# A change to a kernel

A Trainium2 kernel in raw Bass. Each change is traced through the code before it is run; then its result is given, and at the end why.

## The inputs

From the reference program:

~~~python
kernel_name = 'mk_xattn_ffn_d1_seqx_r4_6c2756'
~~~

The reference program's inputs, by name, type and shape:

~~~text
x: float32 [8, 256, 256]
ctx_1024: float32 [8, 256, 256]
L0_xattn_wq: float32 [256, 256]
L0_xattn_bq: float32 [256]
L0_xattn_wk: float32 [256, 256]
L0_xattn_bk: float32 [256]
L0_xattn_wv: float32 [256, 256]
L0_xattn_bv: float32 [256]
L0_ffn_wqkv: float32 [2, 256, 1536]
L0_ffn_q_scale: float32 [2, 64]
L0_ffn_k_scale: float32 [2, 64]
L0_ffn_wo: float32 [2, 512, 256]
L0_ffn_ln_g: float32 [2, 256]
L0_ffn_ln_b: float32 [2, 256]
L0_ffn_w1: float32 [2, 256, 1364]
L0_ffn_b1: float32 [2, 1364]
L0_ffn_w2: float32 [2, 682, 256]
L0_ffn_b2: float32 [2, 256]
~~~

## The kernel

This version passes the check below. Parts that the changes do not touch are left out, as marked.

~~~python
import math
from collections import namedtuple
from contextlib import ExitStack
import concourse.mybir as mybir
import numpy as np
ALU = mybir.AluOpType
ACT = mybir.ActivationFunctionType
F32 = mybir.dt.float32
F32R = mybir.dt.float32r
BF16 = mybir.dt.bfloat16
AX_X = mybir.AxisListType.X
P = 128
B, N, D = 8, 256, 256
T = N // P
KD = D // P
XH, XD = 16, D // 16
LAYERS = 2
H, HD = 8, 64
INNER = H * HD
HP = INNER // P
WINDOW = 128
HID = int(D * 4 * 2 / 3)
J = -(-HID // P)
HID_LAST = HID - (J - 1) * P
WHOLE = (J - 1) * P
HALF = P // 2
LAST = slice(HALF, HALF + HID_LAST)
VW = 32
MASKED = 1e30
BIGGEST = 3e38
GAP = 2
PAIRS_OF_TILES = 3
SLOTS = 4
X_SLOTS = 8
COLUMNS = (1, 0, 2)
EPS = 1e-5
NORM_FLOOR = 1e-12
# ... lines 38 to 60 left out
def in_slots(b):
    return np.broadcast_to(np.asarray(b).reshape(XH // 4, 4, 1, XD), (XH // 4, 4, VW // XD, XD)).reshape(XH // 4, P).T
def laid_out(inputs):
    arrays = {short: np.ascontiguousarray(inputs[name]) for short, name in INPUTS} | constants()
    columns = [in_slots(inputs["L0_xattn_bk"]), in_slots(inputs["L0_xattn_bq"]), arrays.pop("c_low"), arrays.pop("c_picks")]
    arrays["ctx"] = np.ascontiguousarray(np.swapaxes(arrays["ctx"], 1, 2))
    arrays["columns"] = np.ascontiguousarray(np.concatenate(columns, 1))
    return arrays
class Count:
    def __init__(self, sem, keys, by=1):
        self.sem, self.by = sem, by
        self.number = {key: i + 1 for i, key in enumerate(keys)}
    def of(self, *key):
        return self.sem, self.number.get(key, 0) * self.by
Kept = namedtuple("Kept", "ident mhalf floor eps unread zero_row yn table b1 b2 ln mask wqkv wo w1 w2 ident_in y_in table_ready small_in weights_in high low set_up base")
PIECES = ("k", "q", "v", "wo", "w1", "w2")
JOBS = LAYERS * B
def kept_tiles(nc, ctx):
    def sb(name, shape, dt):
        return ctx.enter_context(nc.sbuf_tensor("r_" + name, shape, dt))
    def sem(name):
        return ctx.enter_context(nc.semaphore("r_" + name))
    ident = sb("ident", [P, P], F32)
# ... lines 84 to 87 left out
    zero_row = sb("zero_row", [1, P], F32)
    yn = sb("yn", [P, 2, T, D], F32)
    table = sb("table", [P, LAYERS, 2, 2, T, HD], F32)
    b1 = sb("b1", [P, LAYERS, 2, J], F32)
    b2 = sb("b2", [P, LAYERS, D], F32)
    ln = sb("ln", [P, LAYERS, 2, KD], F32)
    mask = sb("mask", [P, PAIRS_OF_TILES * P], F32)
    def weights(name, shape):
        both = [sb(name + s, shape, F32R) for s in ("hi", "lo")]
        landing = nc.alloc_sbuf_tensor_at("r_" + name + "_landing", shape, F32, offset=nc.sbuf_base - 4 * shape[1] * shape[2])
        return both + [landing]
# ... lines 99 to 107 left out
def parts_of(kept, piece):
    if piece in "kqv":
        c = COLUMNS["kqv".index(piece)]
        return [[w[:, :, c * INNER:(c + 1) * INNER]] for w in kept.wqkv]
    if piece == "wo":
        return [[w[:, :, :]] for w in kept.wo]
    if piece == "w1":
        return [[w[:, :, 0:2 * WHOLE + HID_LAST], w[:, :, 2 * WHOLE + HALF:2 * WHOLE + HALF + HID_LAST]] for w in kept.w1]
    return [[w[:, 0:J - 1], w[0:HID_LAST, J - 1]] for w in kept.w2]
def fetch(engine, io, kept, piece, l):
    if piece in "kqv":
        c = COLUMNS["kqv".index(piece)]
        sources = [io["wqkv"][l].rearrange("(k p) n -> p k n", p=P)[:, :, c * INNER:(c + 1) * INNER]]
    elif piece == "wo":
        sources = [io[piece][l].rearrange("(k p) n -> p k n", p=P)]
    elif piece == "w1":
        source, landing = io["w1"][l].rearrange("(k p) n -> p k n", p=P), kept.w1[2]
        for c in range(2):
            engine.dma_start(landing[:, :, c * WHOLE:(c + 1) * WHOLE],
                             source[:, :, c * HID:c * HID + WHOLE]).then_inc(kept.weights_in["w1"].sem, 16)
            engine.dma_start(landing[:, :, 2 * WHOLE + c * HALF:2 * WHOLE + c * HALF + HID_LAST],
                             source[:, :, c * HID + WHOLE:(c + 1) * HID]).then_inc(kept.weights_in["w1"].sem, 16)
        return
    else:
        sources = [io["w2"][l, 0:(J - 1) * P].rearrange("(k p) n -> p k n", p=P), io["w2"][l, (J - 1) * P:HID]]
    for to, source in zip(parts_of(kept, piece)[2], sources):
        engine.dma_start(to, source).then_inc(kept.weights_in[piece].sem, 16)
def take_high(act, kept, piece, l):
    act.wait_ge(*kept.weights_in[piece].of(l))
    for to, _, landed in zip(*parts_of(kept, piece)):
        done = act.activation(to, landed, ACT.Copy)
    done.then_inc(kept.high[piece].sem, 1)
def take_low(pool, kept, piece, l):
    pool.wait_ge(*kept.high[piece].of(l))
    for taken, to, landed in zip(*parts_of(kept, piece)):
        done = pool.tensor_tensor(to, landed, taken.bitcast(F32), ALU.subtract)
    done.then_inc(kept.low[piece].sem, 1)
def load_vectors(sp, io, kept, turns, scale):
# ... lines 146 to 150 left out
    for l in range(LAYERS):
        for c, name in enumerate(("k_scale", "q_scale")):
            src = io[name][l]
            sp.dma_start(scale[:, l, c, 0], src.partition_broadcast(P)).then_inc(done, 16)
            sp.dma_start(scale[:, l, c, 1, 0:half], src[half:HD].partition_broadcast(P)).then_inc(done, 16)
            sp.dma_start(scale[:, l, c, 1, half:HD], src[0:half].partition_broadcast(P)).then_inc(done, 16)
        for c in range(2):
            src = io["b1"][l][c * HID:(c + 1) * HID]
# ... lines 159 to 161 left out
            sp.dma_start(kept.b1[LAST, l, c, J - 1:J], src[m:HID].rearrange("(p j) -> p j", j=1),
                         allow_slow_non_contiguous=True).then_inc(done, 16)
        sp.dma_start(kept.b2[:, l], io["b2"][l].partition_broadcast(P)).then_inc(done, 16)
        for c, name in enumerate(("ln_g", "ln_b")):
            sp.dma_start(kept.ln[:, l, c], io[name][l].rearrange("(k p) -> p k", p=P),
                         allow_slow_non_contiguous=True).then_inc(done, 16)
VECTORS = 5 + LAYERS * 13
CROSS = {
# ... lines 170 to 183 left out
LAYER = {
# ... lines 185 to 218 left out
SEAM = {'PE': (197, 1, 3), 'ACT': (102, 1, 1, 1, 1), 'DVE': (150, 1, 3), 'POOL': (46, 1, 1)}
def samples(engine):
    listed = [(stage, k + ahead, g) for k in range(-3, B + 2) for stage, ahead, g in CROSS[engine] if 0 <= k + ahead < B]
    if engine == "PE":
        listed.remove(("keys", 0, 0))
        listed.insert(listed.index(("turn_x", 0, 0)), ("keys", 0, 0))
    if engine == "DVE":
        listed.insert(listed.index(("low_x", 0, 0)), ("low_ctx", 0, 0))
    if engine == "POOL":
        listed.remove(("low_ctx", 0, 0))
    return listed
def jobs(engine):
    first = [("clear", 0, 0)] if engine == "POOL" else []
    return first + [(stage, k + ahead, g) for k in range(-4, JOBS + 4) for stage, ahead, g in LAYER[engine] if 0 <= k + ahead < JOBS]
def merged(engine):
    of = [[(0,) + item for item in (samples(engine) if engine in CROSS else [])], [(1,) + item for item in jobs(engine)]]
    listed = []
    for i, n in enumerate(SEAM.get(engine, ())):
        listed += of[i % 2][:n]
        del of[i % 2][:n]
    return listed + of[0] + of[1]
CROSS_RINGS = {"other": (0, 1, 2, 3, 4, 5, 6), "scores": (0, 1, 2, 3, 4, 5, 6), "sums": (7,)}
PER_MAX = 2
def cross_units(stage, s, g):
    if stage in ("keys", "queries", "values", "turn_x", "turn_max", "turn_out"):
        return [("other", (stage, s, g))]
    if stage == "max":
        return [("other", (stage, s, h)) for h in range(PER_MAX * g, PER_MAX * (g + 1))]
    if stage == "scores":
        return [("scores", (stage, s, h)) for h in range(4 * g, 4 * g + 4)]
    return [("sums", (stage, s, g // 2))] if stage == "sum" and g % 2 == 0 else []
LAYER_RINGS = dict.fromkeys(("turn_y", "project", "turn_qk", "scores", "turn_probs", "values", "output", "turn_h", "hidden"), (0, 1, 2, 3, 4, 5, 6)) | {"down": (7,)}
def layer_units(stage, j, g):
    if stage in ("turn_y", "project", "turn_qk", "turn_probs", "turn_h", "hidden"):
        return [(stage, (stage, j, g))]
    if stage == "scores":
        return [(stage, (stage, j, 2 * g)), (stage, (stage, j, 2 * g + 1))]
    if stage == "values" and g % 2 == 0:
        return [(stage, (stage, j, g // 2))]
    return [(stage, (stage, j, 0))] if stage in ("output", "down") and g == 0 else []
# ... lines 259 to 262 left out
        occupant, turn = {}, {}
# ... lines 264 to 272 left out
    def tile(self, phase, unit):
        return self.psum[self.units[phase, unit][0]]
    def wait_emptied(self, pe, phase, unit):
        occupied = self.units[phase, unit][1]
        if occupied:
            of, (stage, n, g) = occupied
            pe.wait_ge(*self.readers[of][stage](n, g))
def cross_attention(nc, io, dram, kept, banks, ctx):
    GROUPS = XH // 4
    def did(order, stage):
        return [(s, g) for name, s, g in samples(order) if name == stage]
    def heads(order, stage, count):
        return [(s, h) for s, g in did(order, stage) for h in range(count * g, count * (g + 1))]
    def sb(name, shape, dt):
        return ctx.enter_context(nc.sbuf_tensor("x_" + name, shape, dt))
    def sem(name):
        return ctx.enter_context(nc.semaphore("x_" + name))
    def count(name, keys, by=1):
        return Count(sem(name), keys, by)
    ident, ident_in = kept.ident, kept.ident_in
# ... lines 293 to 312 left out
    x1 = sb("x1", [P, 2, T, D], F32)
# ... lines 314 to 321 left out
    stats = sb("stats", [P, 2, 2, T, 6], F32)
    mv = sb("mv", [P, 2, 2, T, 2], F32)
# ... lines 324 to 326 left out
    rstd = sb("rstd", [P, 2, 2, T], F32)
# ... lines 328 to 340 left out
    x_in, xres_in, c_in, x1_out, y_out = [[count(f"{name}{b}", [(s,) for s in everyone if s % 2 == b], 16) for b in range(2)]
                                          for name in ("x_in", "xres_in", "c_in", "x1_out", "y_out")]
# ... lines 343 to 366 left out
    def bank(*unit):
        return banks.tile(0, unit)
    def full(*unit):
        return filled[banks.units[0, unit][0]].of(*unit)
    def fills(*unit):
        return filled[banks.units[0, unit][0]].sem
    def wait_for(engine, signal):
        if signal[1] > 0:
            engine.wait_ge(*signal)
    def wait_emptied(pe, *unit):
        banks.wait_emptied(pe, 0, unit)
    def ctx_split(s):
        return (lo_ctx_first, 1) if s == 0 else lo_ctx.of(s, 0)
    last = B - 1
# ... lines 381 to 387 left out
    def sync(sp):
        def load_x(s):
            if s < B:
                wait_for(sp, norm_ready[0].of(s - 2, 0))
                sp.dma_start(xin[:, s % 2], io["x"][s].rearrange("(t p) d -> p t d", p=P)).then_inc(x_in[s % 2].sem, 16)
        def load_ctx(s):
            if s < B:
                if s >= 2:
                    sp.wait_ge(*ctx_split(s - 2))
                sp.dma_start(cin[:, s % 2], io["ctx"][s].rearrange("(k p) n -> p k n", p=P)).then_inc(c_in[s % 2].sem, 16)
        def load_residual(s):
            if s < B:
                wait_for(sp, x1_ready.of(s - 2, T - 1))
                sp.dma_start(xres[:, s % 2], io["x"][s].rearrange("(t p) d -> p t d", p=P)).then_inc(xres_in[s % 2].sem, 16)
        def store(s):
            sp.wait_ge(*x1_ready.of(s, T - 1))
            sp.dma_start(dram["x1"][s].rearrange("(t p) d -> p t d", p=P), x1[:, s % 2]).then_inc(x1_out[s % 2].sem, 16)
            sp.wait_ge(*norm_ready[1].of(s, 0))
            sp.dma_start(dram["y"][s].rearrange("(t p) d -> p t d", p=P), y[:, s % 2]).then_inc(y_out[s % 2].sem, 16)
        load_x(0)
        sp.dma_start(ident[:, :], io["c_ident"]).then_inc(ident_in, 16)
        load_ctx(0)
        sp.dma_start(columns[:, :], io["columns"]).then_inc(columns_in, 16)
# ... lines 411 to 417 left out
        for s in everyone:
# ... lines 419 to 426 left out
            if s == B - 2:
                sp.wait_ge(kept.table_ready, 1)
                for b in range(2):
                    sp.wait_ge(*y_out[b].of(b))
                    sp.dma_start(kept.yn[:, b], dram["y"][b].rearrange("(t p) d -> p t d", p=P)).then_inc(kept.y_in[b].sem, 16)
            if s > 0:
                store(s - 1)
        store(B - 1)
    def tensor(pe):
        pe.wait_ge(ident_in, 16)
        def turn_in(s, kind, src):
            wait_emptied(pe, kind, s, 0)
            for d in range(KD):
                for t in range(T):
                    mm = pe.transpose(bank(kind, s, 0)[:, d * N + t * P:d * N + (t + 1) * P],
                                      src[:, s % 2, t, d * P:(d + 1) * P], ident[:, :])
            mm.then_inc(fills(kind, s, 0), 1)
        def project(s, g, kind, c):
            wait_emptied(pe, kind, s, g)
            for half in range(2):
                of = slice(4 * (2 * g + half), 4 * (2 * g + half) + 4)
                for i, (at, z) in enumerate(((hi, 0), (hi, 1), (lo, 0))):
                    for d in range(KD):
                        w = wslot[z][:, c, d, of].rearrange("p h s r -> p (h s r)")
                        mm = pe.matmul(bank(kind, s, g)[:, half * N:(half + 1) * N], w, at[:, s % 2, c, d],
                                       start=(i == 0 and d == 0), stop=(i == 2 and d == KD - 1))
            mm.then_inc(fills(kind, s, g), 1)
# ... lines 454 to 547 left out
    def scalar(act):
        def load_weights(c):
            act.dma_start(wraw[:, c], io[("wk", "wq", "wv")[c]].rearrange("(k p) n -> p k n", p=P)).then_inc(weights_in[c], 16)
        def high_weights(c):
            act.wait_ge(weights_in[c], 16)
            for s in range(2):
                done = act.activation(wslot[0][:, c, :, :, s], wraw[:, c].rearrange("p k (h r) -> p k h r", r=XD), ACT.Copy)
            done.then_inc(whi_ready, 1)
# ... lines 556 to 561 left out
        def step(stage, s, g):
            b = s % 2
            if stage in ("high_ctx", "high_x"):
                i, done = (0, hi_ctx) if stage == "high_ctx" else (1, hi_x)
                if s >= 2:
                    if i == 0:
                        act.wait_ge(*full("keys", s - 2, 1))
                        act.wait_ge(*full("values", s - 2, 0))
                    else:
                        act.wait_ge(*full("queries", s - 2, 1))
                act.wait_ge(*(c_in[b].of(s) if i == 0 else full("turn_x", s, 0)))
                act.activation(hi[:, b, i], cin[:, b] if i == 0 else bank("turn_x", s, 0)[:, :].rearrange("p (k t) -> p k t", k=KD),
                               ACT.Copy).then_inc(done.sem, 1)
                if s == 0 and i == 0:
                    high_weights(1)
                    act.wait_ge(weights_in[2], 16)
                    act.activation(wv[0][:, :, :], wraw[:, 2], ACT.Copy).then_inc(whi_ready, 1)
                    act.wait_ge(columns_in, 16)
                    act.activation(sel[:, :, :], picks.unsqueeze(2).to_broadcast([P, XH, P]), ACT.Copy).then_inc(sel_cast, 1)
                    act.wait_ge(low_ready, 1)
            if stage == "high_k":
                if s >= 2:
                    act.wait_ge(*full("scores", s - 2, 8 * g + 7))
                act.wait_ge(*full("keys", s, g))
                for half in range(2):
                    c = 2 * g + half
                    done = act.activation(khi[:, b, c], bank("keys", s, g)[:, half * N:(half + 1) * N], ACT.Identity,
                                          bias=bias[:, 0, c:c + 1])
                done.then_inc(k_high.sem, 1)
            if stage == "high_q":
                wait_for(act, q_low.of(s - 1, g))
                act.wait_ge(*full("queries", s, g))
                for half in range(2):
                    c = 2 * g + half
                    done = act.activation(qlow[:, c], bank("queries", s, g)[:, half * N:(half + 1) * N], ACT.Identity,
                                          scale=low[:, 0:1], bias=low_bias[:, c:c + 1])
                done.then_inc(q_high.sem, 1)
            if stage == "low_max":
                wait_for(act, mrow_ready.of(s - 1, 0))
                act.wait_ge(*full("turn_max", s, 0))
                act.activation(mlow[:, :], bank("turn_max", s, 0)[:, 0:N], ACT.Copy, scale=low[:, 0:1]).then_inc(mlow_ready.sem, 1)
            if stage == "exp":
                wait_for(act, probs_used.of(s, g - 2) if g >= 2 else probs_used.of(s - 1, g + 2))
                for h in range(4 * g, 4 * g + 4):
                    act.wait_ge(*full("scores", s, h))
                    act.activation(probs[:, h % X_SLOTS, :], bank("scores", s, h)[:, :],
                                   ACT.Exp, scale=XD ** -0.5).then_inc(probs_ready.sem, 1)
            if stage == "copy_out":
                if s == 0 and g == 0:
                    act.wait_ge(wlo_ready, 3)
                if s >= 2:
                    act.wait_ge(*full("turn_out", s - 2, 1))
                act.wait_ge(*probs_used.of(s, 2 * g + 1))
                act.activation(oT[:, b, 2 * g:2 * g + 2], bank("sum", s, g)[:, :].rearrange("p (g t) -> p g t", g=2),
                               ACT.Copy).then_inc(oT_ready.sem, 1)
                if g == 1 and 0 < s <= len(PIECES):
                    take_high(act, kept, PIECES[s - 1], 0)
        return step
    def gpsimd(pool):
# ... lines 621 to 623 left out
        pool.memset(kept.eps[:, :], EPS).then_inc(kept.set_up, 1)
        pool.memset(kept.zero_row[:, :], 0.0).then_inc(kept.set_up, 1)
        pool.memset(eps[:, :], EPS).then_inc(set_up, 1)
        pool.memset(zeros[:, :], 0.0).then_inc(set_up, 1)
# ... lines 628 to 633 left out
        def root(s, i):
            b = s % 2
            pool.wait_ge(*var_ready[i].of(s, 0))
            pool.tensor_tensor(veps[:, b, i], mv[:, b, i, :, 1], eps[:, :], ALU.add).then_inc(eps_added[i].sem, 1)
            pool.wait_ge(*eps_added[i].of(s, 0))
            pool.tensor_tensor(rstd[:, b, i], veps[:, b, i], mhalf[:, :], ALU.pow).then_inc(rstd_ready[i].sem, 1)
        def normalise(s, i, src, dst):
            b = s % 2
            pool.tensor_tensor(dst[:, b], src[:, b], mv[:, b, i, :, 0].unsqueeze(2).to_broadcast([P, T, D]),
                               ALU.subtract).then_inc(centred[i].sem, 1)
            pool.wait_ge(*centred[i].of(s, 0))
            pool.wait_ge(*rstd_ready[i].of(s, 0))
            pool.tensor_tensor(dst[:, b], dst[:, b], rstd[:, b, i].unsqueeze(2).to_broadcast([P, T, D]),
                               ALU.mult).then_inc(norm_ready[i].sem, 1)
        def step(stage, s, g):
            b = s % 2
            if stage == "norm_in":
                root(s, 0)
                if s >= 2:
                    pool.wait_ge(*full("turn_x", s - 2, 0))
                normalise(s, 0, xin, xn)
            if stage == "low_ctx":
                pool.wait_ge(*hi_ctx.of(s, 0))
                pool.tensor_tensor(lo[:, b, 0], cin[:, b], hi[:, b, 0].bitcast(F32), ALU.subtract).then_inc(lo_ctx.sem, 1)
            if stage == "spread":
                if s >= 1:
                    pool.wait_ge(*full("turn_max", s - 1, 0))
                pool.wait_ge(*max_ready.of(s, XH - 1))
                pool.tensor_tensor(nm8[:, :, :, :], nm[:, b].unsqueeze(2).to_broadcast([P, T, 8, XH]),
                                   zeros[:, :].unsqueeze(1).unsqueeze(1).to_broadcast([P, T, 8, XH]),
                                   ALU.add).then_inc(spread.sem, 1)
            if stage == "residual":
                pool.wait_ge(*xres_in[b].of(s))
                pool.wait_ge(*att_ready.of(s, g))
                pool.tensor_tensor(x1[:, b, g], x1[:, b, g], xres[:, b, g], ALU.add).then_inc(x1_ready.sem, 1)
            if stage == "norm_out":
                root(s, 1)
                wait_for(pool, y_out[b].of(s - 2))
                normalise(s, 1, x1, y)
                if s == 0:
                    pool.wait_ge(kept.small_in, 16 * VECTORS)
                    for l in range(LAYERS):
                        for c in range(2):
                            for i in range(2):
                                last = pool.tensor_tensor(kept.table[:, l, c, i], turns[:, c, i],
                                                          scale[:, l, c, i].unsqueeze(1).to_broadcast([P, T, HD]), ALU.mult)
                    last.then_inc(kept.table_ready, 1)
                if 0 < s <= len(PIECES):
                    take_low(pool, kept, PIECES[s - 1], 0)
        return step
    def vector(dve):
        def low_weights(c):
            dve.wait_ge(whi_ready, c + 1)
            for s in range(2):
                done = dve.tensor_tensor(wslot[1][:, c, :, :, s], wraw[:, c].rearrange("p k (h r) -> p k h r", r=XD),
                                         wslot[0][:, c, :, :, s].bitcast(F32), ALU.subtract)
            done.then_inc(wlo_ready, 1)
        dve.wait_ge(set_up, 5)
        def statistics(s, i, src):
            b = s % 2
            for t in range(T):
                done = dve.bn_stats(stats[:, b, i, t], src[:, b, t])
            done.then_inc(stats_ready[i].sem, 1)
            dve.wait_ge(*stats_ready[i].of(s, 0))
            dve.tensor_copy(carrier[:, :], stats[:, b, i, :, 0])
            for t in range(T):
                done = dve.bn_aggr(mv[:, b, i, t], stats[:, b, i, t])
            done.then_inc(var_ready[i].sem, 1)
        def low_half(s, g, kind, c, high, to):
            for half in range(2):
                i = 2 * g + half
                done = dve.scalar_tensor_tensor(to[:, s % 2, i], bank(kind, s, g)[:, half * N:(half + 1) * N],
                                                bias[:, c, i:i + 1], high[:, i].bitcast(F32), ALU.add, ALU.subtract)
            return done
# ... lines 708 to 771 left out
    return {"SP": sync, "PE": tensor, "ACT": scalar, "POOL": gpsimd, "DVE": vector}, freed
def layers(nc, io, dram, out, kept, banks, freed, ctx):
    def did(order, *stages):
        return [(j, g) for name, j, g in jobs(order) if name in stages]
    TURNS = ((1, 0), (0, 0), (1, 1), (0, 1))
    at = {"next": kept.base}
    def sb(name, shape, dt):
        offset = at["next"]
        at["next"] += -(-4 * math.prod(shape[1:]) // 32) * 32
        return nc.alloc_sbuf_tensor_at("l_" + name, shape, dt, offset=offset)
    def sem(name):
        return ctx.enter_context(nc.semaphore("l_" + name))
    def count(name, keys, by=1):
        return Count(sem(name), keys, by)
    def of_half(name, done, by):
        return [count(f"{name}{b}", [(j,) for j in done if j % 2 == b], by) for b in range(2)]
    ident, yn, table, b1, b2, ln, mask = kept.ident, kept.yn, kept.table, kept.b1, kept.b2, kept.ln, kept.mask
    wqkv, wo, w1, w2 = kept.wqkv, kept.wo, kept.w1, kept.w2
    mhalf, floor, eps, unread, zero_row = kept.mhalf, kept.floor, kept.eps, kept.unread, kept.zero_row
    yT = [sb("yT" + s, [P, 2, 2 * (N + GAP)], F32R) for s in ("hi", "lo")]
    ssq = sb("ssq", [P, 2, T, 2, H], F32)
# ... lines 793 to 796 left out
    qk = sb("qk", [P, 2, 4, HP, N], F32R)
    probs = sb("probs", [P, H, PAIRS_OF_TILES * P], F32)
    nm = sb("nm", [P, 2, H, T], F32)
    total = sb("total", [P, 2, H, T], F32)
    share = sb("share", [P, 2, H, T], F32)
    stats = sb("stats", [P, 2, T, 6], F32)
    mv = sb("mv", [P, 2, T, 2], F32)
    veps = sb("veps", [P, 2, T], F32)
    carrier = sb("carrier", [P, T], F32)
    rstd = sb("rstd", [P, 2, T], F32)
    probsT = sb("probsT", [P, SLOTS, PAIRS_OF_TILES * P], F32)
    y1 = sb("y1", [P, 2, T, D], F32)
    h = sb("h", [P, 2, T, D], F32)
    x1 = sb("x1", [P, T, D], F32)
    zT = [sb("zT" + s, [P, 2, KD, N], F32R) for s in ("hi", "lo")]
    gate = sb("gate", [P, 2, N], F32)
    u = [sb("u" + s, [P, J, N], F32R) for s in ("hi", "lo")]
    uf = sb("uf", [P, 2, N], F32)
    q, k = [[qk[:, :, 2 * i + s] for s in range(2)] for i in range(2)]
    cleared, taken = sem("cleared"), sem("taken")
    filled = {i: count(f"filled{i}", keys) for i, keys in banks.filled_by[1].items()}
    yT_hi, yT_lo = count("yT_hi", did("ACT", "high_y")), count("yT_lo", did("DVE", "low_y"))
    sq_ready, ssq_sum = count("sq_ready", did("ACT", "square")), count("ssq_sum", did("DVE", "sum_squares"))
    floored, terms_ready = count("floored", did("DVE", "floor")), count("terms_ready", did("DVE", "rotate"))
    swapped, norm_ready = count("swapped", did("DVE", "rotate")), count("norm_ready", did("POOL", "power"))
# ... lines 822 to 838 left out
    out_ready = count("out_ready", [key for key in did("POOL", "add_x1") if key[0] >= B])
    shifted, y_out = of_half("shifted", range(JOBS), 5 * 16), of_half("y_out", range(B), 16)
# ... lines 841 to 849 left out
    def bank(*unit):
        return banks.tile(1, unit)
    def full(*unit):
        return filled[banks.units[1, unit][0]].of(*unit)
    def fills(*unit):
        return filled[banks.units[1, unit][0]].sem
    def wait_for(engine, signal):
        if signal[1] > 0:
            engine.wait_ge(*signal)
    def wait_emptied(pe, *unit):
        banks.wait_emptied(pe, 1, unit)
    def wait_freed(engine, what):
        for signal in freed[what]:
            engine.wait_ge(*signal)
    def halves(tile, b):
        return tile[:, b].rearrange("p (d c) -> p d c", d=2)[:, :, 0:N]
    def scaled(j):
        return bank("turn_h", j, 0)[:, :].rearrange("p (d t) -> p d t", d=KD)
    products = ((0, 0), (0, 1), (1, 0))
    def sync(sp):
        def step(stage, j, _):
            l, b = j // B, j % 2
            if stage == "load_y" and j >= 2:
                sp.wait_ge(*y1_ready.of(j - 2, 0))
                if l > 0:
                    sp.wait_ge(*y_out[b].of(j - B))
                sp.dma_start(yn[:, b], dram["y"][j].rearrange("(t p) d -> p t d", p=P)).then_inc(kept.y_in[b].sem, 16)
            if stage == "shift":
                if j == 0:
                    wait_freed(sp, "all")
                sp.wait_ge(*y1_ready.of(j, 0))
                if j >= 2:
                    sp.wait_ge(*(y_out[b].of(j - 2) if j - 2 < B else out_ready.of(j - 2, 0)))
                s = shifted[b].sem
                sp.dma_start(h[:, b, :, 0:P], y1[:, b, :, 0:P]).then_inc(s, 16)
                sp.dma_start(h[1:113, b, :, P:D], y1[0:112, b, :, P:D]).then_inc(s, 16)
                sp.dma_start(h[113:P, b, :, P:D], y1[112:P - 1, b, :, P:D]).then_inc(s, 16)
                sp.dma_start(h[0:1, b, 1, P:D], y1[P - 1:P, b, 0, P:D]).then_inc(s, 16)
                sp.dma_start(h[0:1, b, 0, P:D], zero_row[:, :]).then_inc(s, 16)
            if stage == "fetch_wo" and j == B - 1:
                sp.wait_ge(*y1_ready.of(j, 0))
                fetch(sp, io, kept, "wo", 1)
            if stage == "fetch_w2" and j == B - 1:
                sp.wait_ge(*y2_ready.of(j, 0))
                fetch(sp, io, kept, "w2", 1)
            if stage == "load_x1" and l > 0:
                wait_for(sp, out_out.of(j - 1))
                sp.dma_start(x1[:, :, :], dram["x1"][j - B].rearrange("(t p) d -> p t d", p=P)).then_inc(x1_in.sem, 16)
            if stage == "store_y" and l == 0:
                sp.wait_ge(*y2_ready.of(j, 0))
                sp.dma_start(dram["y"][B + j].rearrange("(t p) d -> p t d", p=P), h[:, b]).then_inc(y_out[b].sem, 16)
            if stage == "store_out" and l > 0:
                sp.wait_ge(*out_ready.of(j, 0))
                sp.dma_start(out[j - B].rearrange("(t p) d -> p t d", p=P), x1[:, :, :]).then_inc(out_out.sem, 16)
        return step
    def tensor(pe):
        def turn(kind, j, src):
            wait_emptied(pe, kind, j, 0)
            for d in range(KD):
                for t in range(T):
                    mm = pe.transpose(bank(kind, j, 0)[:, d * N + t * P:d * N + (t + 1) * P],
                                      src[:, j % 2, t, d * P:(d + 1) * P], ident[:, :])
            mm.then_inc(fills(kind, j, 0), 1)
        def step(stage, j, g):
            l, b = j // B, j % 2
            if stage == "turn_y":
                pe.wait_ge(*kept.y_in[b].of(j))
                turn("turn_y", j, yn)
            if stage == "project":
                t, c = g // 3, g % 3
                if g == 0:
                    if j == 0:
                        pe.wait_ge(cleared, 2)
                    pe.wait_ge(*yT_lo.of(j, 0))
                if t == 0 and j % B == 0:
                    pe.wait_ge(*kept.low["kqv"[c]].of(l))
                wait_emptied(pe, "project", j, g)
                for e, (x, w) in enumerate(products):
                    for d in range(KD):
                        at = t * P + (0 if d == 0 else N + GAP - 1)
                        mm = pe.matmul(bank("project", j, g)[:, :], yT[x][:, b, at:at + P],
                                       wqkv[w][:, d, COLUMNS[c] * INNER:(COLUMNS[c] + 1) * INNER],
                                       start=(e == 0 and d == 0), stop=(e == 2 and d == KD - 1))
                mm.then_inc(fills("project", j, g), 1)
            if stage == "turn_qk":
                c, half = TURNS[g]
                if half == 0:
                    pe.wait_ge(*(k_ready.of(j, T - 1) if c == 0 else q_sum.of(j, T - 1)))
                wait_emptied(pe, "turn_qk", j, g)
                for pr in range(2):
# ... lines 940 to 981 left out
                    if j % B == 0:
                        pe.wait_ge(*kept.low["wo"].of(l))
                    pe.wait_ge(*o_lo.of(j, 1))
                    wait_emptied(pe, "output", j, 0)
                for e, (x, w) in enumerate(products):
                    for p in range(HP):
                        mm = pe.matmul(bank("output", j, 0)[:, g * D:(g + 1) * D], k[x][:, b, p, g * P:(g + 1) * P], wo[w][:, p, :],
                                       start=(e == 0 and p == 0), stop=(e == 2 and p == HP - 1))
                if g == T - 1:
                    mm.then_inc(fills("output", j, 0), 1)
            if stage == "turn_h":
                pe.wait_ge(*h_ready.of(j, 0))
                turn("turn_h", j, h)
            if stage == "hidden":
                if g == 0:
                    if j % B == 0:
                        pe.wait_ge(*kept.low["w1"].of(l))
                    pe.wait_ge(*z_lo.of(j, 0))
                wait_emptied(pe, "hidden", j, g)
                for a in range(2 if g < J - 1 else 1):
                    for e, (w, x) in enumerate(products):
                        for d in range(KD):
                            c = a * WHOLE + g * P if g < J - 1 else 2 * WHOLE
                            mm = pe.matmul(bank("hidden", j, g)[:, a * N:(a + 1) * N], w1[w][:, d, c:c + P], zT[x][:, b, d],
                                           start=(e == 0 and d == 0), stop=(e == 2 and d == KD - 1))
                mm.then_inc(fills("hidden", j, g), 1)
            if stage == "down":
                if g == 0:
                    if j % B == 0:
                        pe.wait_ge(*kept.low["w2"].of(l))
                    wait_emptied(pe, "down", j, 0)
                pe.wait_ge(*u_lo.of(j, g))
                for t in range(T):
                    for e, (x, w) in enumerate(products):
                        mm = pe.matmul(bank("down", j, 0)[:, t * D:(t + 1) * D], u[x][:, g, t * P:(t + 1) * P], w2[w][:, g, :],
                                       start=(e == 0 and g == 0 and t == 0), stop=(e == 2 and g == J - 1), skip_group_check=True)
                mm.then_inc(u_used.sem if g < J - 1 else fills("down", j, 0), 1)
        return step
    def scalar(act):
        act.wait_ge(kept.set_up, 4)
        def step(stage, j, g):
            l, b = j // B, j % 2
            if stage == "high_y":
                if j == 0:
                    wait_freed(act, "queries")
                if j >= 2:
                    act.wait_ge(*full("project", j - 2, 5))
                act.wait_ge(*full("turn_y", j, 0))
                act.activation(halves(yT[0], b), bank("turn_y", j, 0)[:, :].rearrange("p (d t) -> p d t", d=KD),
                               ACT.Copy).then_inc(yT_hi.sem, 1)
            if stage == "square":
# ... lines 1033 to 1035 left out
                act.wait_ge(*full("project", j, 3 * t + c))
                wait_for(act, ssq_sum.of(j, g - 2) if g >= 2 else ssq_sum.of(j - 1, g + 2))
                act.activation(sq[:, c], bank("project", j, 3 * t + c)[:, :], ACT.Square).then_inc(sq_ready.sem, 1)
            if stage == "copy_v":
# ... lines 1040 to 1065 left out
            if stage == "exp":
# ... lines 1067 to 1069 left out
                for t in range(T):
                    at = slice(t * P, t * P + (t + 1) * P)
                    last = act.activation(probs[:, g, at], probs[:, g, at], ACT.Exp, scale=-1.0,
                                          bias=nm[:, b, g, t:t + 1], accum_out=total[:, b, g, t:t + 1])
                last.then_inc(exp_ready.sem, 1)
            if stage == "copy_turned":
                if j == 0 and g == 0:
                    wait_freed(act, "all")
                act.wait_ge(*full("turn_probs", j, g))
                wait_for(act, probsT_used.of(j, g // 2 - 2) if g >= 4 else probsT_used.of(j - 1, g // 2 + 2))
                act.activation(probsT[:, g % SLOTS, :], bank("turn_probs", j, g)[:, 0:PAIRS_OF_TILES * P],
                               ACT.Copy).then_inc(probsT_ready.sem, 1)
# ... lines 1082 to 1088 left out
            if stage == "gelu":
                rows, at = (slice(0, P), slice(N, 2 * N)) if g < J - 1 else (LAST, slice(0, N))
                act.wait_ge(*full("hidden", j, g))
                wait_for(act, uf_ready.of(j, g - 2) if g >= 2 else uf_ready.of(j - 1, g + J - 2))
                act.activation(gate[rows, g % 2], bank("hidden", j, g)[rows, at], ACT.Gelu,
                               bias=b1[rows, l, 1, g:g + 1]).then_inc(gate_ready.sem, 1)
            if stage == "high_u":
                r = P if g < J - 1 else HID_LAST
                if j >= 1:
                    act.wait_ge(*(u_used.of(j - 1, g) if g < J - 1 else full("down", j - 1, 0)))
                act.wait_ge(*uf_ready.of(j, g))
                act.activation(u[0][0:r, g], uf[0:r, g % 2], ACT.Copy).then_inc(u_hi.sem, 1)
        return step
    def gpsimd(pool):
        pool.wait_ge(kept.set_up, 4)
        def step(stage, j, g):
            l, b = j // B, j % 2
            if stage == "clear":
                wait_freed(pool, "queries")
                for i in range(2):
                    pool.memset(yT[i][:, :, N + GAP - 1:N + GAP].bitcast(F32), 0.0).then_inc(cleared, 1)
            if stage == "power":
                t, c = g // 2, g % 2
                pool.wait_ge(*floored.of(j, g))
                pool.tensor_tensor(rnorm[:, b, t, c], ssq[:, b, t, c], mhalf[:, :], ALU.pow).then_inc(norm_ready.sem, 1)
            if stage == "add_q":
                m = 4 * b + 2 * g + 1
                pool.wait_ge(*terms_ready.of(j, 2 * g + 1))
                pool.tensor_tensor(rot[:, m], rot[:, m], rot[:, 9], ALU.add).then_inc(q_sum.sem, 1)
            if stage == "scale_k":
                slot = rot[:, 4 * b + 2 * g].rearrange("p (h d) -> p h d", d=HD)
                pool.wait_ge(*norm_ready.of(j, 2 * g))
                pool.wait_ge(*k_sum.of(j, g))
                pool.tensor_tensor(slot, slot, rnorm[:, b, g, 0].unsqueeze(2).to_broadcast([P, H, HD]),
                                   ALU.mult).then_inc(k_ready.sem, 1)
            if stage == "divide":
                pool.wait_ge(*share_ready.of(j, g))
                for t in range(T):
                    p = probs[:, g, t * P:t * P + (t + 1) * P]
                    last = pool.tensor_tensor(p, p, share[:, b, g, t:t + 1].to_broadcast([P, (t + 1) * P]), ALU.mult)
                last.then_inc(probs_ready.sem, 1)
            if stage == "root":
                pool.wait_ge(*var_ready.of(j, 0))
                pool.tensor_tensor(veps[:, b], mv[:, b, :, 1], eps[:, :], ALU.add).then_inc(eps_added.sem, 1)
                pool.wait_ge(*eps_added.of(j, 0))
                pool.tensor_tensor(rstd[:, b], veps[:, b], mhalf[:, 0:T], ALU.pow).then_inc(rstd_ready.sem, 1)
            if stage == "add_bias":
                if j == 0:
                    wait_freed(pool, "all")
                    for i in range(2):
                        pool.memset(u[i][:, J - 1].bitcast(F32), 0.0).then_inc(cleared, 1)
                pool.wait_ge(*full("turn_h", j, 0))
                for t in range(T):
                    last = pool.tensor_tensor(h[:, b, t], y1[:, b, t], b2[:, l], ALU.add)
                last.then_inc(y1b_ready.sem, 1)
            if stage == "low_u":
                r = P if g < J - 1 else HID_LAST
                pool.wait_ge(*u_hi.of(j, g))
                pool.tensor_tensor(u[1][0:r, g], uf[0:r, g % 2], u[0][0:r, g].bitcast(F32), ALU.subtract).then_inc(u_lo.sem, 1)
            if stage == "add_x1" and l > 0:
                pool.wait_ge(*x1_in.of(j))
                pool.wait_ge(*y2_ready.of(j, 0))
                for t in range(T):
                    last = pool.tensor_tensor(x1[:, t], h[:, b, t], x1[:, t], ALU.add)
                last.then_inc(out_ready.sem, 1)
            if stage == "new_low" and j == B - 1:
                take_low(pool, kept, PIECES[g], 1)
        return step
    def vector(dve):
        dve.wait_ge(kept.set_up, 4)
        def step(stage, j, g):
            l, b = j // B, j % 2
            t, c = g // 2, g % 2
            if stage == "low_y":
                if j == 0:
                    wait_freed(dve, "queries")
                dve.wait_ge(*yT_hi.of(j, 0))
                dve.tensor_tensor(halves(yT[1], b), bank("turn_y", j, 0)[:, :].rearrange("p (d t) -> p d t", d=KD),
                                  halves(yT[0], b).bitcast(F32), ALU.subtract).then_inc(yT_lo.sem, 1)
            if stage == "sum_squares":
                dve.wait_ge(*sq_ready.of(j, g))
                dve.tensor_reduce(ssq[:, b, t, c], sq[:, c].rearrange("p (h d) -> p h d", d=HD),
                                  AX_X, ALU.add).then_inc(ssq_sum.sem, 1)
            if stage == "rotate":
                src = bank("project", j, 3 * t + c)[:, :].rearrange("p (h d) -> p h d", d=HD)
# ... lines 1174 to 1177 left out
                if j > 0 or t > 0:
                    dve.wait_ge(*(k_sum, q_sum)[c].of(*((j, 0) if t > 0 else (j - 1, 1))))
                dve.tensor_tensor(second[:, :, 0:half], src[:, :, half:HD],
                                  table[:, l, c, 1, t, 0:half].unsqueeze(1).to_broadcast([P, H, half]), ALU.mult)
# ... lines 1182 to 1191 left out
            if stage == "add_k":
                m = 4 * b + 2 * g
                dve.wait_ge(*terms_ready.of(j, 2 * g))
                dve.tensor_tensor(rot[:, m], bank("project", j, 3 * g)[:, :], rot[:, 8], ALU.add).then_inc(k_sum.sem, 1)
            if stage == "low_qk":
                if g == 0 and j < 2:
# ... lines 1198 to 1203 left out
            if stage == "max":
# ... lines 1205 to 1212 left out
                for t in range(T):
                    at = slice(t * P, t * P + (t + 1) * P)
                    last = dve.tensor_tensor_reduce(probs[:, g, at], bank("scores", j, g)[:, at], mask[:, at],
                                                    rnorm[:, b, t, 1, g:g + 1], BIGGEST, ALU.add, ALU.min, nm[:, b, g, t:t + 1])
                last.then_inc(max_ready.sem, 1)
            if stage == "invert":
                dve.wait_ge(*exp_ready.of(j, g))
# ... lines 1220 to 1222 left out
                dve.tensor_tensor(k[1][:, b, 2 * g:2 * g + 2], bank("values", j, g)[:, :].rearrange("p (r t) -> p r t", r=2),
                                  k[0][:, b, 2 * g:2 * g + 2].bitcast(F32), ALU.subtract).then_inc(o_lo.sem, 1)
            if stage == "add_y":
                if j == 0:
                    wait_freed(dve, "all")
                wait_for(dve, y1b_ready.of(j - 2, 0))
                dve.wait_ge(*full("output", j, 0))
                dve.tensor_tensor(y1[:, b], bank("output", j, 0)[:, :].rearrange("p (t d) -> p t d", t=T), yn[:, b],
                                  ALU.add).then_inc(y1_ready.sem, 1)
            if stage == "stats":
                dve.wait_ge(*shifted[b].of(j))
                for t in range(T):
                    last = dve.bn_stats(stats[:, b, t], h[:, b, t])
                last.then_inc(stats_ready.sem, 1)
                dve.wait_ge(*stats_ready.of(j, 0))
                dve.reciprocal(carrier[:, :], stats[:, b, :, 0])
                for t in range(T):
                    last = dve.bn_aggr(mv[:, b, t], stats[:, b, t])
                last.then_inc(var_ready.sem, 1)
            if stage == "norm":
                dve.wait_ge(*rstd_ready.of(j, 0))
                for t in range(T):
                    last = dve.tensor_scalar(h[:, b, t], h[:, b, t], mv[:, b, t, 0:1], rstd[:, b, t:t + 1],
                                             ALU.subtract, ALU.mult)
                last.then_inc(h_ready.sem, 1)
            if stage == "scale_z":
                dve.wait_ge(*full("turn_h", j, 0))
                for d in range(KD):
                    last = dve.tensor_scalar(scaled(j)[:, d], scaled(j)[:, d],
                                             ln[:, l, 0, d:d + 1], ln[:, l, 1, d:d + 1], ALU.mult, ALU.add)
                last.then_inc(z_ready.sem, 1)
            if stage == "low_z":
                dve.wait_ge(*z_hi.of(j, 0))
                dve.tensor_tensor(zT[1][:, b], scaled(j), zT[0][:, b].bitcast(F32), ALU.subtract).then_inc(z_lo.sem, 1)
            if stage == "gate_up":
                r, rows = (P, slice(0, P)) if g < J - 1 else (HID_LAST, LAST)
                dve.wait_ge(*gate_ready.of(j, g))
                wait_for(dve, u_lo.of(j, g - 2) if g >= 2 else u_lo.of(j - 1, g + J - 2))
                dve.scalar_tensor_tensor(uf[0:r, g % 2], bank("hidden", j, g)[0:r, 0:N], b1[rows, l, 0, g:g + 1],
                                         gate[rows, g % 2], ALU.add, ALU.mult).then_inc(uf_ready.sem, 1)
            if stage == "add_down":
                dve.wait_ge(*full("down", j, 0))
                dve.wait_ge(*y1b_ready.of(j, 0))
                dve.tensor_tensor(h[:, b], bank("down", j, 0)[:, :].rearrange("p (t d) -> p t d", t=T), h[:, b],
                                  ALU.add).then_inc(y2_ready.sem, 1)
        return step
    stored = [y_out[b].of(B - 2 + b) for b in range(2)] + [out_out.of(JOBS - 1)]
    return {"SP": sync, "PE": tensor, "ACT": scalar, "POOL": gpsimd, "DVE": vector, "stored": stored}
INPUTS = (("x", "x"), ("ctx", "ctx_1024"), ("wq", "L0_xattn_wq"), ("wk", "L0_xattn_wk"),
          ("wv", "L0_xattn_wv"), ("bv", "L0_xattn_bv"), ("wqkv", "L0_ffn_wqkv"),
          ("q_scale", "L0_ffn_q_scale"), ("k_scale", "L0_ffn_k_scale"), ("wo", "L0_ffn_wo"),
          ("ln_g", "L0_ffn_ln_g"), ("ln_b", "L0_ffn_ln_b"), ("w1", "L0_ffn_w1"), ("b1", "L0_ffn_b1"),
          ("w2", "L0_ffn_w2"), ("b2", "L0_ffn_b2"))
def build(nc, io, out):
    dram = {
        "x1": nc.dram_tensor("x1", (B, N, D), F32).ap(),
        "y": nc.dram_tensor("y", ((LAYERS + 1) * B, N, D), F32).ap(),
    }
    with ExitStack() as ctx:
        kept = kept_tiles(nc, ctx)
        banks = Banks([ctx.enter_context(nc.psum_tensor(f"ps{i}", [P, 512], F32)) for i in range(8)])
        cross, freed = cross_attention(nc, io, dram, kept, banks, ctx)
        layer = layers(nc, io, dram, out, kept, banks, freed, ctx)
        def both(name, engine):
            steps = cross[name](engine), layer[name](engine)
            for phase, stage, n, g in merged(name):
                steps[phase](stage, n, g)
        block = ctx.enter_context(nc.Block())
        @block.sync
        def _(sp):
            both("SP", sp)
            for done in layer["stored"]:
                sp.wait_ge(*done)
        @block.tensor
        def _(pe):
            both("PE", pe)
        @block.scalar
        def _(act):
            both("ACT", act)
        @block.gpsimd
        def _(pool):
            both("POOL", pool)
        @block.vector
        def _(dve):
            both("DVE", dve)
def kernel(**inputs):
    import concourse.bacc as bacc
    from concourse.bass_utils import run_bass_kernel_spmd
    nc = bacc.Bacc("TRN2", target_bir_lowering=False, num_devices=1)
    arrays = laid_out(inputs)
    io = {k: nc.dram_tensor("in_" + k, a.shape, mybir.dt.from_np(a.dtype), kind="ExternalInput").ap()
          for k, a in arrays.items()}
    out = nc.dram_tensor("out_dram", (B, N, D), F32, kind="ExternalOutput").ap()
    build(nc, io, out)
    r = run_bass_kernel_spmd(nc, [{"in_" + k: a for k, a in arrays.items()}], core_ids=[0])
    return r.results[0]["out_dram"]
~~~

## The check

Each version is built for the chip and then run in the instruction-level simulator with its race detector on. The run must end, and the outputs must be finite and agree with the reference within bounds. A version can fail by a data race, a semaphore race, a deadlock, NaN or inf, wrong values, a read of memory that it has not written, or a refusal by the build. The simulator fills memory that was never written with NaN and refuses most reads of bytes that still belong to an earlier tile.

## Change 1, to the kernel above

~~~diff
--- before.py
+++ after.py
@@ -806,7 +806,7 @@
     rstd = sb("rstd", [P, 2, T], F32)
     probsT = sb("probsT", [P, SLOTS, PAIRS_OF_TILES * P], F32)
     y1 = sb("y1", [P, 2, T, D], F32)
-    h = sb("h", [P, 2, T, D], F32)
+    h = sb("h", [P, 3, T, D], F32)
     x1 = sb("x1", [P, T, D], F32)
     zT = [sb("zT" + s, [P, 2, KD, N], F32R) for s in ("hi", "lo")]
     gate = sb("gate", [P, 2, N], F32)
@@ -877,15 +877,15 @@
             if stage == "shift":
                 if j == 0:
                     wait_freed(sp, "all")
+                if j >= 3:
+                    sp.wait_ge(*(y_out[1 - b].of(j - 3) if j - 3 < B else out_ready.of(j - 3, 0)))
+                s, c = shifted[b].sem, j % 3
+                sp.dma_start(h[0:1, c, 0, P:D], zero_row[:, :]).then_inc(s, 16)
                 sp.wait_ge(*y1_ready.of(j, 0))
-                if j >= 2:
-                    sp.wait_ge(*(y_out[b].of(j - 2) if j - 2 < B else out_ready.of(j - 2, 0)))
-                s = shifted[b].sem
-                sp.dma_start(h[:, b, :, 0:P], y1[:, b, :, 0:P]).then_inc(s, 16)
-                sp.dma_start(h[1:113, b, :, P:D], y1[0:112, b, :, P:D]).then_inc(s, 16)
-                sp.dma_start(h[113:P, b, :, P:D], y1[112:P - 1, b, :, P:D]).then_inc(s, 16)
-                sp.dma_start(h[0:1, b, 1, P:D], y1[P - 1:P, b, 0, P:D]).then_inc(s, 16)
-                sp.dma_start(h[0:1, b, 0, P:D], zero_row[:, :]).then_inc(s, 16)
+                sp.dma_start(h[1:113, c, :, P:D], y1[0:112, b, :, P:D]).then_inc(s, 16)
+                sp.dma_start(h[113:P, c, :, P:D], y1[112:P - 1, b, :, P:D]).then_inc(s, 16)
+                sp.dma_start(h[:, c, :, 0:P], y1[:, b, :, 0:P]).then_inc(s, 16)
+                sp.dma_start(h[0:1, c, 1, P:D], y1[P - 1:P, b, 0, P:D]).then_inc(s, 16)
             if stage == "fetch_wo" and j == B - 1:
                 sp.wait_ge(*y1_ready.of(j, 0))
                 fetch(sp, io, kept, "wo", 1)
@@ -897,7 +897,7 @@
                 sp.dma_start(x1[:, :, :], dram["x1"][j - B].rearrange("(t p) d -> p t d", p=P)).then_inc(x1_in.sem, 16)
             if stage == "store_y" and l == 0:
                 sp.wait_ge(*y2_ready.of(j, 0))
-                sp.dma_start(dram["y"][B + j].rearrange("(t p) d -> p t d", p=P), h[:, b]).then_inc(y_out[b].sem, 16)
+                sp.dma_start(dram["y"][B + j].rearrange("(t p) d -> p t d", p=P), h[:, j % 3]).then_inc(y_out[b].sem, 16)
             if stage == "store_out" and l > 0:
                 sp.wait_ge(*out_ready.of(j, 0))
                 sp.dma_start(out[j - B].rearrange("(t p) d -> p t d", p=P), x1[:, :, :]).then_inc(out_out.sem, 16)
@@ -908,13 +908,13 @@
             for d in range(KD):
                 for t in range(T):
                     mm = pe.transpose(bank(kind, j, 0)[:, d * N + t * P:d * N + (t + 1) * P],
-                                      src[:, j % 2, t, d * P:(d + 1) * P], ident[:, :])
+                                      src[:, t, d * P:(d + 1) * P], ident[:, :])
             mm.then_inc(fills(kind, j, 0), 1)
         def step(stage, j, g):
             l, b = j // B, j % 2
             if stage == "turn_y":
                 pe.wait_ge(*kept.y_in[b].of(j))
-                turn("turn_y", j, yn)
+                turn("turn_y", j, yn[:, b])
             if stage == "project":
                 t, c = g // 3, g % 3
                 if g == 0:
@@ -991,7 +991,7 @@
                     mm.then_inc(fills("output", j, 0), 1)
             if stage == "turn_h":
                 pe.wait_ge(*h_ready.of(j, 0))
-                turn("turn_h", j, h)
+                turn("turn_h", j, h[:, j % 3])
             if stage == "hidden":
                 if g == 0:
                     if j % B == 0:
@@ -1139,7 +1139,7 @@
                         pool.memset(u[i][:, J - 1].bitcast(F32), 0.0).then_inc(cleared, 1)
                 pool.wait_ge(*full("turn_h", j, 0))
                 for t in range(T):
-                    last = pool.tensor_tensor(h[:, b, t], y1[:, b, t], b2[:, l], ALU.add)
+                    last = pool.tensor_tensor(h[:, j % 3, t], y1[:, b, t], b2[:, l], ALU.add)
                 last.then_inc(y1b_ready.sem, 1)
             if stage == "low_u":
                 r = P if g < J - 1 else HID_LAST
@@ -1149,7 +1149,7 @@
                 pool.wait_ge(*x1_in.of(j))
                 pool.wait_ge(*y2_ready.of(j, 0))
                 for t in range(T):
-                    last = pool.tensor_tensor(x1[:, t], h[:, b, t], x1[:, t], ALU.add)
+                    last = pool.tensor_tensor(x1[:, t], h[:, j % 3, t], x1[:, t], ALU.add)
                 last.then_inc(out_ready.sem, 1)
             if stage == "new_low" and j == B - 1:
                 take_low(pool, kept, PIECES[g], 1)
@@ -1232,7 +1232,7 @@
             if stage == "stats":
                 dve.wait_ge(*shifted[b].of(j))
                 for t in range(T):
-                    last = dve.bn_stats(stats[:, b, t], h[:, b, t])
+                    last = dve.bn_stats(stats[:, b, t], h[:, j % 3, t])
                 last.then_inc(stats_ready.sem, 1)
                 dve.wait_ge(*stats_ready.of(j, 0))
                 dve.reciprocal(carrier[:, :], stats[:, b, :, 0])
@@ -1242,7 +1242,7 @@
             if stage == "norm":
                 dve.wait_ge(*rstd_ready.of(j, 0))
                 for t in range(T):
-                    last = dve.tensor_scalar(h[:, b, t], h[:, b, t], mv[:, b, t, 0:1], rstd[:, b, t:t + 1],
+                    last = dve.tensor_scalar(h[:, j % 3, t], h[:, j % 3, t], mv[:, b, t, 0:1], rstd[:, b, t:t + 1],
                                              ALU.subtract, ALU.mult)
                 last.then_inc(h_ready.sem, 1)
             if stage == "scale_z":
@@ -1263,7 +1263,7 @@
             if stage == "add_down":
                 dve.wait_ge(*full("down", j, 0))
                 dve.wait_ge(*y1b_ready.of(j, 0))
-                dve.tensor_tensor(h[:, b], bank("down", j, 0)[:, :].rearrange("p (t d) -> p t d", t=T), h[:, b],
+                dve.tensor_tensor(h[:, j % 3], bank("down", j, 0)[:, :].rearrange("p (t d) -> p t d", t=T), h[:, j % 3],
                                   ALU.add).then_inc(y2_ready.sem, 1)
         return step
     stored = [y_out[b].of(B - 2 + b) for b in range(2)] + [out_out.of(JOBS - 1)]
~~~

### Trace

**Step 1. The hunks.**
- `h` grows from `[P, 2, T, D]` to `[P, 3, T, D]`. `x1`, `zT`, `gate`, `u` and `uf` move up.
- `shift`: the slot becomes `c = j % 3` and the reuse wait names job `j - 3` on `y_out[1 - b]` or `out_ready`. The zero-row DMA and the reuse wait move ahead of the `y1_ready(j)` wait. There are still five DMAs of 16 on `shifted[b]`.
- `store_y` reads `h[:, j % 3]`.
- `turn` takes an already sliced source: `yn[:, b]` or `h[:, j % 3]`.
- `add_bias`, `add_x1`, `stats`, `norm` and `add_down` use `h[:, j % 3]`.

**Step 2. Constants and space.** HID is 682, J is 6, WHOLE is 640, HID_LAST is 42 and JOBS is 16. The added slot is 2 * 256 * 4 = 2048 bytes per partition.
- Kept weights: 2 * (12288 + 4096 + 11264 + 6144) = 67584 bytes. The other visible kept tiles add about 13 KB.
- Layer tiles: `yT` 8256, `qk` 32768, `probs` 12288, `probsT` 6144, `y1` 4096, new `h` 6144, `x1` 2048, `zT` 8192, `gate` 2048, `u` 12288, `uf` 2048. The use of `rot` up to index 9 suggests ten slots, 20480 bytes, and `sq` suggests 4096.
- The sum is near 203000 bytes against 212992, the roughly 208 KiB the Trainium skill on SBUF gives as usable. Some declarations are left out, so this is an estimate. It leaves about 10 KB for what else is left out.

**Step 3. Do the moved tiles land on cross-attention data still in use?** Layer tiles start at `kept.base` and overlay that phase. The tiles gated only by "queries" include `yT`, which lies before `h` and keeps its address. `h` is first written after `wait_freed(sp, "all")`. Slot 2 is first written at j = 2 on the same SP stream, after that wait. `u` is cleared after `wait_freed(pool, "all")`. `zT`, `gate` and `uf` are filled only downstream of `turn_h`, hence of `shift`. `x1` is loaded by SP for l > 0. Closed by the "all" wait in `shift`, which still stands first.

**Step 4. Reuse of a slot of `h`.** Jobs 0, 1 and 2 write slots 0, 1 and 2 with no reuse wait. Job 3 has b = 1 and waits `y_out[0].of(0)`, value 16, the parity of job 0. Job 10 waits `y_out[1].of(7)`, value 64. Job 11 waits `out_ready.of(8, 0)`, value 1. Job 15 waits `out_ready.of(12, 0)`, value 5.

Are all readers of job j - 3 behind that signal? The store or `add_x1` waits `y2_ready`. `add_down` waits `y1b_ready`, which follows `full("turn_h")`, which follows `h_ready`, `stats` and `shifted`. All engine readers and the last writer are therefore done. The early zero-row DMA stands after this wait too.

**Step 5. Does each slot get complete data?** Partition 0, columns P to D, gets zeros at t = 0 and `y1[P-1, t=0]` at t = 1. Partitions 1 to 112 and 113 to 127 get the shifted rows. Columns 0 to P get the direct copy. The regions are disjoint, so DMA order among them is immaterial. Every DMA that reads `y1` still stands below `sp.wait_ge(*y1_ready.of(j, 0))`. `stats` needs all 80 increments.

**Step 6. Is `y1` still protected at depth 2?** `add_y(j)` waits `y1b_ready(j - 2)`. That implies `turn_h(j - 2)`, hence `stats(j - 2)` and the completed shift DMAs. Pool's own read of `y1` precedes the increment. Closed.

**Step 7. Can the early zero-row DMA fill the wrong count on `shifted[b]`?** Its 16 increments could matter to `stats(j - 2)`. The old `shift(j)` waited `y_out[b].of(j - 2)` on SP, and the passing version would hang unless SP issued `store_y(j - 2)` earlier. That order is unchanged for l = 0, and `store_y(j - 2)` waits `y2_ready(j - 2)`, past `stats(j - 2)`. Jobs up to 9 are closed.

For jobs 10 to 15, `store_y` has no body. SP has passed `y1_ready(j - 1)` in `shift(j - 1)`. This orders the increment if DVE runs `stats(j - 2)` before `add_y(j - 1)`. The DVE list is in the left-out `LAYER` lines. The printed dependencies do not demand a reversed order, and the two are a full job apart, but the line itself cannot be quoted.

**Step 8. Can two stores of one parity now overlap on `y_out`?** The old `shift(j - 1)` waited `y_out(j - 3)`, so `store_y(j - 1)` always came after that store had landed. The new `shift(j - 1)` waits only job j - 4. The Trainium skill on DMA warns that two DMAs in flight on one semaphore can satisfy a threshold by a mix of increments. For j = 3, the question is whether `store_y(2)` can be in flight when SP waits `y_out[0] >= 16` for job 0.

If SP issues `shift(3)` before `store_y(2)`, the wait itself separates the two. The same wait then separates 2 from 4 and 4 from 6, and covers the `load_y` waits of values 16 to 48 for l > 0. If `store_y(2)` came first, this wait would not be what separates them. The order is in the left-out `LAYER` list. With `store_y(j - 1)` ahead of `shift(j)`, the old reuse wait on j - 2 would follow `y2_ready(j - 1)` and a third slot would gain little. This suggests shift first but does not prove it.

**Step 9. Deadlock.** `shift(j)` now depends on job j - 3, whose store or `add_x1` precedes the j - 2 event already required by the passing version. Moving this older wait ahead of `y1_ready(j)` adds no cycle: job j - 3 finishes without `shift(j)`.

**Step 10. Operands and the renamed source.** `turn` indexes `src[:, t, d * P:(d + 1) * P]`: `yn[:, b]` and `h[:, j % 3]` are `[P, T, D]`, so the transpose inputs keep shape `[P, P]`. Pool touches only SBUF in `add_bias` and `add_x1`. DVE `add_down` reads one PSUM operand and one SBUF operand. `bn_stats` and `tensor_scalar` keep shape and dtype.

**Step 11. Same-engine neighbours.** `norm` in place still follows `rstd_ready`, and PE follows `h_ready`. `add_bias` follows the PE read. `add_down` waits `y1b_ready`. Every printed use of `h` now carries `j % 3`, so no stage mixes slots.

**Step 12. Weighing.** No printed line shows a certain fault. The riskiest access is the early zero-row DMA into the slot of job j - 3. It is closed by the `y_out[1 - b].of(j - 3)` or `out_ready.of(j - 3, 0)` wait above it. The remaining doubt is a semaphore race on `y_out` or `shifted`, hanging on issue orders in left-out lines. The likely pipelined order closes both, so the forecast is a pass.

Verdict before the run: it passes the check (chance of passing: 68 in 100).

### Result

The version passed the check.

## Why change 1 passed

A near version failed with a data race:

~~~text
RaceCondition: Single-core race (core 0)
READ(l_h_72) without proper synchronization with prior op WRITE(l_h_72) that updates l_shifted0 to 416, but this READ only waited on l_shifted0 >= 400. The prior op is SDMA packets on HWDGE queue of SP (qSPDynamicHW) engines 0,1,2,3,4,5,6,7,8,9,10,11,12,13,14,15 (#159 on engine 0).
Prior Instruction I-330 :  SP DMACopy wait:S[l_y_out1]>=64 out=[dt.float32@l_h_72_set+640:[[1536, 1], [8, 16], [1, 8]]] in=[dt.float32@r_zero_row_set:[[128, 1], [8, 16], [1, 8]]] queue=qSPDynamicHW mode=Copy oob_is_err=True cce_op=AluOpType.bypass single_packet=False ant_dge_precooked=False  update:S[l_shifted0]+=16
[cut]
~~~

From that version to this one:

~~~diff
--- before.py
+++ after.py
@@ -909,5 +909,5 @@
                 for t in range(T):
                     mm = pe.transpose(bank(kind, j, 0)[:, d * N + t * P:d * N + (t + 1) * P],
-                                      src[:, j % 2, t, d * P:(d + 1) * P], ident[:, :])
+                                      src[:, t, d * P:(d + 1) * P], ident[:, :])
             mm.then_inc(fills(kind, j, 0), 1)
         def step(stage, j, g):
@@ -915,5 +915,5 @@
             if stage == "turn_y":
                 pe.wait_ge(*kept.y_in[b].of(j))
-                turn("turn_y", j, yn)
+                turn("turn_y", j, yn[:, b])
             if stage == "project":
                 t, c = g // 3, g % 3
@@ -992,5 +992,5 @@
             if stage == "turn_h":
                 pe.wait_ge(*h_ready.of(j, 0))
-                turn("turn_h", j, h)
+                turn("turn_h", j, h[:, j % 3])
             if stage == "hidden":
                 if g == 0:
~~~

The change could most easily have broken at a reader of `h` left on the old two-slot index, because `turn` hard-coded `src[:, j % 2, ...]`. Here it takes a sliced source, and `turn("turn_h", j, h[:, j % 3])` reads the slot that `norm` filled. `yn` keeps two slots through `turn("turn_y", j, yn[:, b])`.

The near version left `turn` at `j % 2`. The message's write is the early zero-row DMA of job 10:
- It waits `l_y_out1>=64`, the fourth odd store, job 7.
- Element offset 640 is 512 + 128, so slot 1, t = 0, column P.
- It raises `l_shifted0` from 400 (jobs 0, 2, 4, 6, 8 at 80 each) to 416.

The reader is cut off, but is likely job 9's `turn_h`. 9 % 2 = 1, whereas its data is in slot 9 % 3 = 0. Its dependency chain knows `l_shifted0` only to job 8, and nothing in `shift` for job 10 waits for it. The code's rule is that every accessor must use the slot index that the reuse wait protects.

With `j % 3`, slot 1's previous user is job 7. The wait `y_out[1 - b].of(j - 3)` covers that job through `y2_ready`, `y1b_ready` and `full("turn_h", ...)`. By the code, the near version would also read wrong data: job 2 would transpose slot 0 instead of slot 2 (values not run).

On a chip. No chip run of this version is shown, and a pass in the simulator leaves that open.

The trace in hindsight. The forecast was right. Steps 10 and 11 decided it: the first follows `turn` to `h[:, j % 3]`, the second finds that "no stage mixes slots". Step 4 supplies the reuse chain, and its value 64 for job 10 matches the message.



Step 2 estimated `rot` and `sq`, whose declarations are left out; the build's acceptance settles the space. Steps 7 and 8 rested on the left-out `LAYER` order. The pass settles their doubts about `shifted` and `y_out` for the checker only, and does not show which order the list has. Step 12 ranked the zero-row DMA as riskiest. It is indeed the message's writer, but the near version's defect was the stale slot in `turn`.

To carry over. When a buffer's slot count changes, follow every reader, including helpers that index the slot internally and serve several buffers, and check that each uses the modulus that the writer and the reuse wait assume.
